# A change to a kernel

A Trainium2 kernel in raw Bass. Each change is traced through the code before it is run; then its result is given, and at the end why.

## The inputs

From the reference program:

~~~python
kernel_name = 'mk_conv_seq_d2_conv_nhwc256_87b617'
~~~

The reference program's inputs, by name, type and shape:

~~~text
x: float32 [4, 64, 64, 256]
L0_conv_norm_g: float32 [256]
L0_conv_norm_b: float32 [256]
L0_conv_in_proj_W: float32 [256, 768]
L0_conv_fwd_xproj_W: float32 [384, 64]
L0_conv_fwd_dt_W: float32 [48, 384]
L0_conv_fwd_dt_b: float32 [384]
L0_conv_fwd_A_log: float32 [384, 8]
L0_conv_fwd_D: float32 [384]
L0_conv_bwd_xproj_W: float32 [384, 64]
L0_conv_bwd_dt_W: float32 [48, 384]
L0_conv_bwd_dt_b: float32 [384]
L0_conv_bwd_A_log: float32 [384, 8]
L0_conv_bwd_D: float32 [384]
L0_conv_dw_kernel: float32 [3, 3, 1, 384]
L0_conv_pw_W: float32 [384, 384]
L0_conv_gate: float32 [384]
L0_conv_out_W: float32 [384, 256]
L0_conv_norm2_g: float32 [256]
L0_conv_norm2_b: float32 [256]
L0_conv_fuse_W1: float32 [256, 512]
L0_conv_fuse_b1: float32 [512]
L0_conv_fuse_W2: float32 [512, 256]
L0_conv_fuse_b2: float32 [256]
L1_conv_Wf: float32 [256, 32]
L1_conv_bf: float32 [32]
L1_conv_Wg: float32 [256, 32]
L1_conv_bg: float32 [32]
L1_conv_Wh: float32 [256, 256]
L1_conv_bh: float32 [256]
L1_conv_Wo: float32 [256, 256]
L1_conv_bo: float32 [256]
L1_conv_gamma: float32 [1]
~~~

## The kernel

This version passes the check below. Parts that the changes do not touch are left out, as marked.

~~~python
from contextlib import ExitStack
import concourse.bass as bass
from concourse import mybir
ALU = mybir.AluOpType
ACT = mybir.ActivationFunctionType
AX = mybir.AxisListType
F32 = mybir.dt.float32
F32R = mybir.dt.float32r
P = 128
B, H, W, C = 4, 64, 64, 256
INNER = 384
STATES = 8
RANK = 48
CK = C // 8
EPS = 1e-5
KB = C // P
CB = INNER // P
TOK = 512
TILES = B * H * W // TOK
PER_IMAGE = H * W // TOK
ROWS = TOK // W
# ... lines 22 to 49 left out
QUARTERS = 4
# ... lines 51 to 61 left out
FRONT_BANKS, BACK_BANKS, STATE_BANKS = 3, 2, 3
# ... lines 63 to 87 left out
def exact(k):
    return isinstance(k, int)
# ... lines 90 to 98 left out
    it = iteration_of(tile, step)
# ... lines 100 to 107 left out
    it = iteration_of(tile, step)
    begun = begun_in(it)
    same = [s for s in begun[:begun.index(step)] if BANK_OF[s] == BANK_OF[step]]
# ... lines 111 to 114 left out
    before = begun_in(it - 1) if exact(it) else begun_in(it)
# ... lines 116 to 122 left out
    same = [s for s in BACK_JOBS if s.startswith(BY_DVE) == dve]
# ... lines 124 to 133 left out
    first, here = 0, {}
    for step, n in counts:
# ... lines 136 to 142 left out
def layer0(nc, keep, x, w, f_d, g_d, v_d, xres_d):
    ctx = ExitStack()
    with ctx:
        def sb(name, shape, dt=F32):
            return ctx.enter_context(nc.sbuf_tensor(name, shape, dt))
        def sem(name):
            return ctx.enter_context(nc.semaphore(name))
        gamma_sb = keep["gamma"]
        ident, ones = keep["ident"], keep["ones"]
# ... lines 152 to 161 left out
        value_w = sb("value_w", [P, KB, C])
        conv_w = over("conv_w", "keys", 3072, [CB, 9, CK])
        eye = sb("eye", [P, CK])
        n_cols = 4 * KB + 3 * CB + 4 + KB
        col = sb("col", [P, n_cols])
        at = iter(range(n_cols))
# ... lines 168 to 170 left out
        bh_c = [next(at) for _ in range(KB)]
        mix = sb("mix", [P, 4, CB])
        diag = sb("mix_diag", [P, 2, CB, P])
        fg_bias = sb("fg_bias", [P, 1])
        in_bias = sb("in_bias", [P, 2 * CB])
        proj_bias = sb("proj_bias", [P, 1])
        mixed_bias = sb("mixed_bias", [P, CB])
        halo_bias = sb("halo_bias", [P, CB, 2 * TILES])
        eps = sb("eps", [P, 1])
        rates = over("rates", "values_high", 0, [2, STATES, INNER])
        bias_row = sb("bias_row", [64 + RANK, 2 * INNER + C], F32R)
        dtb_row = bias_row[:, 0:2 * INNER].rearrange("p (d c) -> p d c", d=2)
        b2_row = bias_row[:, 2 * INNER:]
        two = sb("two", [64 + RANK, P], F32R)
        taps = sb("taps", [P, CB, 9])
        edge = sb("edge", [P, 2 * TILES])
        res_bc = keep["res_bc"]
# ... lines 188 to 193 left out
        xp = sb("xp", [P, 2, CB, ROWS + 2, W + 2])
# ... lines 195 to 214 left out
        hid = sb("hid", [P, 2 * KB, TOK])
        h2 = hid[:, 0:2, :].rearrange("p i (t c) -> p (i t) c", t=2)
        v_st = hid[:, :, :].bitcast(F32R).rearrange("p (i t) c -> p i t c", i=2)
        fg_hi = sb("fg_hi", [P, TOK], F32R)
        fg_lo = sb("fg_lo", [P, TOK], F32R)
        psF = [ctx.enter_context(nc.psum_tensor(f"psF{i}", [P, 512], F32)) for i in range(FRONT_BANKS)]
# ... lines 221 to 226 stand in the diff
        bias_ok = sem("bias_ok")
        bias_raw = dt[0:66, 0, 0, 0:3, :].rearrange("p t c -> p (t c)")[:, 0:2 * INNER + C]
        x_tok = x.rearrange("b (j wr dr) (wc dc) c -> (b j) dr dc wr wc c", wr=ROWS // 2, dr=2, dc=2)
        x_row = x.rearrange("b h w c -> (b h) w c")
        def load_front(sp, f):
# ... lines 232 to 234 left out
            below = B * H - 1 if f == TILES - 1 else ROWS * f + ROWS
# ... lines 236 to 249 left out
        rates_ok = sem("rates_ok")
# ... lines 251 to 265 left out
        res_stored = sem("res_stored")
        apart = sem("apart")
        conv_begun = sem("conv_begun")
        early_full = sem("early_full")
        early_out = sem("early_out")
# ... lines 271 to 276 stand in the diff
            here = {"front": (1,), "noback": (0, 1), "all": (-1, 0, 1), "tail": (-1, 0), "back": (-1,)}[part]
            for step, at in map(target, order):
                if at in here:
                    yield step, k + at, at
        def iterations(body):
            body(-1, 1, "front")
            body(0, 0, "noback")
            for k in range(1, TILES - 1):
                body(k, k % 2, "all")
            body(TILES - 1, 1, "tail")
# ... lines 287 to 289 left out
        def _(sp):
            load_back(sp, 0)
            def load_next_maxima():
                sp.wait_ge(front_full, front_job(TILES - 1, "z2"))
                sp.wait_ge(fg_stored, 96 * PER_IMAGE)
                sp.dma_start(keep["queries"][0:SPLIT, :].bitcast(F32), g_d[0]).then_inc(keep["queries_loaded"], 16)
                for j in range(PER_IMAGE):
                    sp.dma_start(keep["keys_max"][0:SPLIT, j, :].bitcast(F32), f_d[j]).then_inc(keep["part_loaded"][j], 16)
            def load_next_values():
                sp.wait_ge(state_ok, TILE_OPS * TILES)
                sp.wait_ge(arg_ok, CHAINS * TILES)
                sp.wait_ge(front_full, front_job(TILES - 1, "pw2"))
                sp.wait_ge(v_stored, 32 * PER_IMAGE)
                for j in range(PER_IMAGE):
                    sp.dma_start(keep["keys"][0:SPLIT, j, :].bitcast(F32), f_d[j]).then_inc(keep["kv_loaded"][j], 16)
                    for name, c0 in (("values_high", 0), ("values_low", C)):
                        sp.dma_start(keep[name][:, j * T:j * T + T, :].bitcast(F32), v_d[j, :, :, c0:c0 + C]).then_inc(keep["kv_loaded"][j], 16)
            def body(k, par, part):
                g = k - 1
                if part in ("all", "front", "noback") and not (exact(k) and k + 2 > TILES - 1):
                    sp.wait_ge(front_full, front_job(k + 1, "xnth"))
# ... lines 311 to 335 left out
        def _(pe):
            def turn(out, in_):
                return pe.transpose(out, in_, ident[:, :])
            def front(step, f, par):
# ... lines 340 to 353 left out
                elif kind == "xnth":
                    for kb in range(KB):
                        mm = turn(bank[:, kb * P:(kb + 1) * P], xf[:, T, kb * P:(kb + 1) * P])
                elif kind in ("inx", "z", "proj"):
                    if kind == "inx":
                        cb, dr = int(i) // 2, int(i) % 2
                        outs, src = bank[:, 0:TOK // 2 + W], xnt[:, :, dr, :]
                        wts = in_w[:, :, cb * P:(cb + 1) * P]
                    else:
                        outs = bank[:, :].rearrange("p (h n) -> p h n", h=2)
                        src = xnt[:, :, :, 0:TOK // 2]
# ... lines 365 to 368 left out
                    for kb in range(KB):
                        mm = pe.matmul(outs, wts[:, kb, :], src[:, kb], start=kb == 0, stop=kb == KB - 1)
                elif kind == "bct":
                    pe.wait_ge(front_out, front_job(f, "proj"))
                    for t in range(T):
                        mm = turn(bank[:, t * P:(t + 1) * P], proj_sb[:, t * P:(t + 1) * P])
                elif kind == "conv":
# ... lines 376 to 385 left out
                    for dx in range(3):
                        for cb in range(CB):
                            out = psF[front_bank(f, f"conv{cb}")][:, :].rearrange("p (r w) -> p r w", r=ROWS)
                            for i in range(QUARTERS):
                                r0, o0 = CK * i, CK * ((i + cb) % QUARTERS)
                                mm = pe.matmul(out[o0:o0 + CK], conv_w[r0:r0 + CK, cb, 3 * dy + dx, :],
                                               xp[r0:r0 + CK, par, cb, dy:dy + ROWS, dx:dx + W],
                                               start=dy == 0 and dx == 0, stop=dy == 2 and dx == 2)
                    if dy == 2:
                        mm.then_inc(front_full, CB)
                    return
                elif kind == "pw":
                    if i == "0":
                        pe.wait_ge(front_out, front_job(f, "conv2"))
                    for cb in range(CB):
                        mm = pe.matmul(bank[:, :], pw_w[:, cb, int(i) * P:int(i) * P + P], conv_sb[:, cb, :],
                                       start=cb == 0, stop=cb == CB - 1)
                elif step.startswith("dt"):
# ... lines 404 to 408 left out
                    if f == 0:
                        pe.wait_ge(loaded, 16 * n_loads)
                        pe.wait_ge(bias_ok, 4)
                    banks = [psF[front_bank(f, f"dt{d}{t}")] for d in "fb"]
                    for d in range(2):
                        r0 = 64 * d
                        pe.matmul(banks[d][:, 0:INNER], proj_sb[r0:r0 + RANK, t * P:(t + 1) * P],
                                  dt_w[r0:r0 + RANK, :], start=True, stop=False)
                    for d in range(2):
                        r0 = 64 * d
                        mm = pe.matmul(banks[d][:, 0:INNER], two[r0:r0 + RANK, :], dtb_row[r0:r0 + RANK, d, :],
                                       start=False, stop=True)
                    mm.then_inc(front_full, 2)
                    return
                elif kind == "xk":
                    pe.wait_ge(front_out, front_job(f, f"inx{2 * int(i) + 1}"))
# ... lines 425 to 430 stand in the diff
                bank = psB[at % BACK_BANKS]
# ... lines 432 to 438 stand in the diff
                if kind == "yt":
                    pe.wait_ge(front_out, front_job(g, f"pw{i}"))
                    pe.matmul(bank[:, :], diag[:, 0, i, :], gel[:, i, :], start=True, stop=False)
                    for dr in range(2):
                        src = xp[:, par, i, 1 + dr:dr + ROWS:2, 1:W + 1].rearrange("p wr (wc dc) -> p dc wr wc", dc=2)
                        pe.matmul(bank[:, dr * 256:(dr + 1) * 256], diag[:, 1, i, :], src, start=False, stop=False)
# ... lines 445 to 447 left out
                    for t in range(T):
                        mm = pe.matmul(bank[:, t * P:(t + 1) * P], y_tok[:, par, t, i * P:(i + 1) * P], ident[:, :],
                                       start=False, stop=t == T - 1)
                elif kind == "out":
                    if i == 0:
                        pe.wait_ge(back_dve, emptied(g, "yt2")[1])
                    for t in range(2):
                        for cb in range(CB):
                            t4 = 2 * i + t
                            mm = pe.matmul(bank[:, t * C:(t + 1) * C], y_ch[:, cb, t4 * P:(t4 + 1) * P],
                                           out_w[:, cb, :], start=cb == 0, stop=cb == CB - 1)
                elif kind == "h2t":
                    if i == 0:
                        pe.wait_ge(norm2_ok, g + 1)
                    for t in range(T):
                        mm = turn(bank[:, t * P:(t + 1) * P], h2[:, t, i * P:(i + 1) * P])
                elif kind == "w1":
                    if i == 0:
                        pe.wait_ge(back_act, emptied(g, "h2t1")[1])
                    for kb in range(KB):
                        mm = pe.matmul(bank[:, :], w1[:, kb, i * P:(i + 1) * P], xt[:, kb, :],
                                       start=kb == 0, stop=kb == KB - 1)
                elif kind == "w2":
                    if i == 0:
                        pe.wait_ge(back_act, emptied(g, "w13")[1])
                    for t in range(2):
# ... lines 474 to 477 left out
                        mm = pe.matmul(bank[:, t * C:(t + 1) * C], two[:, :], b2_row, start=False, stop=True)
                elif kind == "x1t":
                    if i == 0:
                        pe.wait_ge(back_dve, emptied(g, "w21")[1])
                    for t in range(T):
                        mm = turn(bank[:, t * P:(t + 1) * P], xb[:, t, i * P:(i + 1) * P])
                elif kind == "fg":
                    if i == 0:
                        pe.wait_ge(back_act, emptied(g, "x1t1")[1])
                    for kb in range(KB):
                        mm = pe.matmul(bank[0:2 * CK, :], fg_w[:, kb, :], xt[:, kb, :],
                                       start=kb == 0, stop=kb == KB - 1)
                elif kind == "v":
                    for t in range(2):
                        for kb in range(KB):
                            t4 = 2 * i + t
                            mm = pe.matmul(bank[:, t * C:(t + 1) * C], xt[:, kb, t4 * P:(t4 + 1) * P],
                                           value_w[:, kb, :], start=kb == 0, stop=kb == KB - 1)
                mm.then_inc(back_full, 1)
            def early_max(r):
                if r == 0:
                    pe.wait_ge(keep["queries_loaded"], 16)
                if r < PER_IMAGE:
                    pe.wait_ge(keep["part_loaded"][r], 16)
                if r < FRONT_BANKS:
                    pe.wait_ge(front_out, front_job(TILES - 1, "pw2"))
                else:
                    pe.wait_ge(early_out, r - FRONT_BANKS + 1)
                qt, j = r // PER_IMAGE, r % PER_IMAGE
                pe.matmul(psF[r % FRONT_BANKS][:, :], keep["queries"][0:SPLIT, qt * P:(qt + 1) * P],
                          keep["keys_max"][0:SPLIT, j, :], start=True, stop=True).then_inc(early_full, 1)
            def body(k, par, part):
                for step, tile, at in steps(PE_ORDER, k, part):
# ... lines 511 to 520 stand in the diff
            tables = []
            def table(name):
                if tables[-1:] != [name]:
                    act.preload_act_table_set(name)
                    tables.append(name)
            def front(step, f, par):
                if f == 0 and step in ("ln1_std", "ln1_norm"):
                    return
                if step == "ln1_std":
                    table("natural_log_exp_and_others")
                    act.wait_ge(stats1_ok, 3 * f + 2)
                    nc.scalar.activation(std1[:, :, :], mv1[:, :, 1:2], ACT.Ln, bias=eps[:, :]).then_inc(log1_ok, 1)
                    act.wait_ge(log1_ok, f + 1)
                    nc.scalar.activation(std1[:, :, :], std1[:, :, :], ACT.Exp, scale=-0.5).then_inc(std1_ok, 1)
# ... lines 535 to 555 left out
                elif job.startswith("inx"):
# ... lines 557 to 561 left out
                    dst = xp[:, par, cb, 1 + dr:dr + ROWS:2, 1:W + 1].rearrange("p wr (wc dc) -> p dc wr wc", dc=2)
# ... lines 563 to 569 left out
                elif job == "bct":
                    if not (exact(f) and f < 2):
                        act.wait_ge(state_ok, TILE_OPS * (f - 1))
                    src = bank[:, :].rearrange("p (t d r) -> p t d r", t=T, d=2)[:, :, :, RANK:RANK + 2 * STATES]
                    last = nc.scalar.activation(bc[:, par, :, :, :], src, ACT.Copy)
                elif job.startswith("conv"):
                    for dr in range(2):
                        src = bank[:, :].rearrange("p (wr dr wc dc) -> p dr dc wr wc", dr=2, dc=2, wr=ROWS // 2)
# ... lines 578 to 717 left out
        def _(dve):
# ... lines 719 to 789 left out
            def states(k, par, slot, j):
# ... lines 791 to 800 left out
                for q, op in part_of_slot(slot, j):
# ... lines 802 to 804 left out
                    if op == "p1":
# ... lines 806 to 813 left out
                        nc.vector.scalar_tensor_tensor(s_t, u[:, d, t0, :], scalar(q, t0, "b"), s_t,
                                                       ALU.mult, ALU.mult).then_inc(state_ok, 1)
                    elif kind == "m":
                        done(q, "y2")
                        nc.vector.scalar_tensor_tensor(s_t, s_t, scalar(q, t, "c"), dec[:, q % RING, T - 2, :],
                                                       ALU.mult, ALU.mult).then_inc(state_ok, 1)
                    elif kind == "z" and q in OWN_AT:
                        done(q, "m3")
                        dve.wait_ge(u_mul, multiplied(k, 1, T - 1))
                        nc.vector.scalar_tensor_tensor(dec[:, q % RING, T - 2, :], u[:, 1, t, :],
                                                       direct[:, par, t // (T - 1), 1, :], s_t,
                                                       ALU.mult, ALU.add).then_inc(state_ok, 1)
                    elif kind == "z":
                        done(q, "y2")
                        nc.vector.scalar_tensor_tensor(dec[:, q % RING, T - 2, :], s_t, scalar(q, t, "c"),
                                                       dec[:, q % RING, T - 2, :], ALU.mult,
                                                       ALU.mult).then_inc(state_ok, 1)
                    elif kind == "p":
                        done(q, "y1")
                        dve.wait_ge(exp_ok, 2 * (CHAINS * k + q) + 2)
                        nc.vector.tensor_tensor(s_t, s_t, dec[:, q % RING, step - 1, :],
                                                ALU.mult).then_inc(state_ok, 1)
                    elif kind == "s":
                        done(q, f"p{step}")
                        nc.vector.scalar_tensor_tensor(s_t, u[:, d, t, :], scalar(q, t, "b"), s_t,
                                                       ALU.mult, ALU.add).then_inc(state_ok, 1)
                    else:
                        y_t = y_tok[:, par, t, :]
                        done(q, f"s{step}")
                        if q == 0:
                            nc.vector.tensor_scalar(y_t, s_t, scalar(q, t, "c"), None, ALU.mult).then_inc(state_ok, 1)
                        else:
# ... lines 846 to 856 stand in the diff
                                                       ALU.mult)
                for kind in range(2):
                    for cb in range(CB):
                        last = nc.vector.tensor_scalar(diag[:, kind, cb, :], ident[:, :], mix[:, 1 + kind, cb:cb + 1],
                                                       None, ALU.mult)
                last.then_inc(taps_ok, 1)
            def early_reduce(r):
                dve.wait_ge(early_full, r + 1)
                qt, j = r // PER_IMAGE, r % PER_IMAGE
                nc.vector.tensor_reduce(keep["part_max"][:, qt, j:j + 1], psF[r % FRONT_BANKS][:, :], AX.X,
                                        ALU.max).then_inc(early_out, 1)
            def body(k, par, part):
                own_bank = None
                for step, tile, at in steps(DVE_ORDER, k, part):
                    if part == "back":
                        for r in EARLY_DVE.get(step, []):
                            early_reduce(r)
                    if step.startswith("st"):
                        states(k, par, int(step[2:]) // PIECES, int(step[2:]) % PIECES)
                        own_bank = psS[int(step[2:]) // PIECES % STATE_BANKS]
                    elif is_back(step) or step.startswith("ln2"):
                        back(step, tile, 1 - par, own_bank)
                    else:
# ... lines 880 to 895 stand in the diff
        xproj_raw = m["xt"][:, 0, 0:CB * P].rearrange("p (cb n) -> p cb n", cb=CB)
        xproj_g = m["xt"][:, 1, 0:KB * P].rearrange("p (kb n) -> p kb n", kb=KB)
# ... lines 898 to 913 stand in the diff
        zeroed = sem("zeroed")
        split_done, split_done_dve = sem("split_done"), sem("split_done_dve")
        def channels(v):
            return v.rearrange("(b p) -> p b", p=P)
# ... lines 918 to 925 stand in the diff
            (bo_bc, w["bo"].partition_broadcast(P)),
            (m["gamma_sb"][:, :], w["gamma"].partition_broadcast(P)),
        ]
        for i, (weight, bias) in enumerate((("Wf", "bf"), ("Wg", "bg"))):
            loads.append((m["fg_w"][:, :, i * CK:(i + 1) * CK], rows(w[weight])))
            loads.append((m["fg_bias"][i * CK:(i + 1) * CK, 0:1], w[bias].rearrange("(p o) -> p o", o=1)))
        for cb in range(CB):
            for i in range(QUARTERS):
                o0, c0 = CK * ((i + cb) % QUARTERS), cb * P + CK * i
                loads.append((m["pw_w"][o0:o0 + CK, cb, :], w["pw_W"][c0:c0 + CK, :]))
        vectors = []
        for c, v in ((m["g1_c"], w["norm_g"]), (m["b1_c"], w["norm_b"]), (m["gate_c"], w["gate"]),
                     (m["bh_c"], w["bh"]), (m["df_c"], w["fwd_D"]), (m["db_c"], w["bwd_D"]),
                     (m["g2_c"], w["norm2_g"]), (m["b2_c"], w["norm2_b"]), (m["fb1_c"], w["fuse_b1"])):
            vectors.append((col[:, c[0]:c[-1] + 1], channels(v)))
        biases = []
        for d, v in enumerate((w["fwd_dt_b"], w["bwd_dt_b"])):
            for r0 in (0, 64):
                biases.append((bias_raw[r0:r0 + 2, d * INNER:(d + 1) * INNER], v.partition_broadcast(2)))
        biases.append((bias_raw[0:2, 2 * INNER:], w["fuse_b2"].partition_broadcast(2)))
        dw = w["dw_kernel"].rearrange("kh kw o (cb p) -> cb p (kh kw o)", p=P)
# ... lines 947 to 953 stand in the diff
                for d, v in enumerate((w["fwd_A_log"], w["bwd_A_log"])):
                    sp.dma_start(m["y_tok"][64 * d:64 * d + 1, :, :, :].rearrange("p a t c -> p (a t c)"),
                                 v.rearrange("c n -> (c n)").partition_broadcast(1)).then_inc(m["rates_loaded"], 16)
                for dst, src in loads[:FIRST_LOADS]:
                    sp.dma_start(dst, src).then_inc(loaded_first, 16)
# ... lines 959 to 975 stand in the diff
                nc.gpsimd.memset(m["two"][0:2, :].bitcast(F32), 1.0).then_inc(zeroed, 1)
# ... lines 977 to 1061 stand in the diff
                last.then_inc(split_done, 1)
# ... lines 1063 to 1073 stand in the diff
                last.then_inc(stats1_ok, 1)
                dve.wait_ge(stats1_ok, 1)
# ... lines 1076 to 1130 stand in the diff
MAX_STEPS = 26
MAX_AT = {}
for _r in range(KEYS):
    MAX_AT.setdefault(_r * MAX_STEPS // KEYS, []).append(_r)
MAX_REDUCE, MAX_SPREAD, MAX_ROWS = MAX_STEPS, MAX_STEPS + 2, MAX_STEPS + 2
AHEAD = 2
DEPTH = 4
SUMS_AT, TURN_AT = 2, (4, 6)
RES_AT = (4, 8, 12, 16)
def layer1(nc, keep, f_d, g_d, v_d, xres_d, out):
    ctx = ExitStack()
    with ctx:
        def sb(name, shape, dt=F32):
            return ctx.enter_context(nc.sbuf_tensor(name, shape, dt))
        def ps(name):
            return ctx.enter_context(nc.psum_tensor(name, [P, 512], F32))
        def sem(name):
            return ctx.enter_context(nc.semaphore(name))
        ident, ones, gamma_sb = keep["ident"], keep["ones"], keep["gamma"]
# ... lines 1150 to 1189 left out
        res_ok = sem("res_ok")
# ... lines 1191 to 1223 left out
                        nc.gpsimd.tensor_tensor(res[:, par, qt, :], res[:, par, qt, :], keep["res_bc"][:, :],
                                                ALU.add).then_inc(res_ok, 1)
# ... lines 1226 to 1488 left out
def build(nc, x, w, out):
# ... lines 1490 to 1493 left out
    with ExitStack() as ctx:
        keep = {
            "ident": ctx.enter_context(nc.sbuf_tensor("ident", [P, P], F32)),
            "ones": ctx.enter_context(nc.sbuf_tensor("ones", [P, P], F32)),
            "gamma": ctx.enter_context(nc.sbuf_tensor("gamma_sb", [P, 1], F32)),
            "res_bc": ctx.enter_context(nc.sbuf_tensor("res_bc", [P, C], F32)),
            "queries": ctx.enter_context(nc.sbuf_tensor("queries", [P, TOK], F32R)),
            "part_max": ctx.enter_context(nc.sbuf_tensor("part_max", [P, T, PER_IMAGE], F32)),
            "queries_loaded": ctx.enter_context(nc.semaphore("queries_loaded")),
            "part_loaded": [ctx.enter_context(nc.semaphore(f"part_loaded{j}")) for j in range(PER_IMAGE)],
            "kv_loaded": [ctx.enter_context(nc.semaphore(f"kv_loaded{j}")) for j in range(PER_IMAGE)],
            "const_ok": ctx.enter_context(nc.semaphore("const_ok")),
# ... lines 1506 to 1510 left out
        ctx.enter_context(nc.sbuf_tensor("space", [P, sum(sizes) // 4], F32))
# ... lines 1512 to 1536 left out
~~~

## The check

Each version is built for the chip and then run in the instruction-level simulator with its race detector on. The run must end, and the outputs must be finite and agree with the reference within bounds. A version can fail by a data race, a semaphore race, a deadlock, NaN or inf, wrong values, a read of memory that it has not written, or a refusal by the build. The simulator fills memory that was never written with NaN and refuses most reads of bytes that still belong to an earlier tile.

## Change 1, to the kernel above

~~~diff
--- before.py
+++ after.py
@@ -221,6 +221,10 @@
         psB = [ctx.enter_context(nc.psum_tensor(f"psB{i}", [P, 512], F32)) for i in range(BACK_BANKS)]
         psS = [ctx.enter_context(nc.psum_tensor(f"psS{i}", [P, 512], F32)) for i in range(STATE_BANKS)]
         rates_loaded = sem("rates_loaded")
+        hid_t_full = sem("hid_t_full")
+        hid_t_ok = sem("hid_t_ok")
+        value_full = sem("value_full")
+        value_ok = sem("value_ok")
         x_loaded = sem("x_loaded")
         xb_loaded = sem("xb_loaded")
         taps_ok = sem("taps_ok")
@@ -271,6 +275,8 @@
         loaded = sem("loaded")
         bias_loaded = sem("bias_loaded")
         res_ok = sem("res_ok")
+        wh, wo, wh_t = (hid[:, i, :].rearrange("p (b c) -> p b c", b=KB) for i in range(3))
+        bh_rep = hid[:, 3, 0:KB * P].rearrange("p (b c) -> p b c", b=KB)
         bo_bc = hid[:, 3, KB * P:KB * P + C]
         n_loads = prepare(nc, w, locals())
         def steps(order, k, part):
@@ -425,6 +431,20 @@
                     for t in range(T):
                         mm = turn(bank[:, t * P:(t + 1) * P], x_ch[:, int(i), t * P:(t + 1) * P])
                 mm.then_inc(front_full, 1)
+            def turn_value_weights():
+                for jb in range(KB):
+                    for cb in range(KB):
+                        mm = turn(psB[0][:, (jb * KB + cb) * P:(jb * KB + cb + 1) * P], wh[:, cb, jb * P:(jb + 1) * P])
+                mm.then_inc(hid_t_full, 1)
+            def join_value_weights():
+                pe.wait_ge(hid_t_ok, 1)
+                for cb in range(KB):
+                    for jb in range(KB):
+                        pe.matmul(psB[1][:, cb * C:(cb + 1) * C], wh_t[:, jb, cb * P:(cb + 1) * P], wo[:, jb, :],
+                                  start=jb == 0, stop=jb == KB - 1)
+                for jb in range(KB):
+                    mm = pe.matmul(psB[0][:, 0:C], bh_rep[:, jb, :], wo[:, jb, :], start=jb == 0, stop=jb == KB - 1)
+                mm.then_inc(value_full, 1)
             def back(step, g, par):
                 kind, i = step[:-1], int(step[-1])
                 at = BACK_JOBS.index(step)
@@ -432,7 +452,9 @@
                 if at >= BACK_BANKS:
                     dve, n = emptied(g, BACK_JOBS[at - BACK_BANKS])
                     pe.wait_ge(back_dve if dve else back_act, n)
-                elif not (exact(g) and g == 0):
+                elif exact(g) and g == 0:
+                    pe.wait_ge(value_ok, 1)
+                else:
                     last = max(j for j in range(len(BACK_JOBS)) if j % BACK_BANKS == at % BACK_BANKS)
                     dve, n = emptied(g - 1, BACK_JOBS[last])
                     pe.wait_ge(back_dve if dve else back_act, n)
@@ -511,10 +533,14 @@
                     if part == "back":
                         for r in EARLY_PE.get(step, []):
                             early_max(r)
+                    if part == "noback" and step == "xnt0":
+                        join_value_weights()
                     if is_back(step):
                         back(step, tile, 1 - par)
                     else:
                         front(step, tile, 1 - par if at == 1 else par)
+                    if part == "front" and step == "xnth":
+                        turn_value_weights()
             iterations(body)
         @block.scalar
         def _(act):
@@ -846,11 +872,43 @@
                             y_before(q, step)
                             nc.vector.scalar_tensor_tensor(y_t, s_t, scalar(q, t, "c"), y_t,
                                                            ALU.mult, ALU.add).then_inc(state_ok, 1)
+            def finish_bias_rows():
+                parts = [(bias_row[r0:r0 + 2, 0:n], bias_raw[r0:r0 + 2, 0:n], r0)
+                         for r0, n in ((0, 2 * INNER + C), (64, 2 * INNER))]
+                dve.wait_ge(bias_loaded, 16 * 5)
+                for row, raw, r0 in parts:
+                    last = nc.vector.tensor_copy(row, raw)
+                last.then_inc(bias_ok, 1)
+                dve.wait_ge(bias_ok, 1)
+                for row, raw, r0 in parts:
+                    last = nc.vector.tensor_tensor(raw, raw, row.bitcast(F32), ALU.subtract)
+                last.then_inc(bias_ok, 1)
+                dve.wait_ge(bias_ok, 2)
+                for row, raw, r0 in parts:
+                    last = nc.vector.tensor_scalar(raw, raw, ident[r0:r0 + 2, r0 + 1:r0 + 2], None, ALU.mult)
+                last.then_inc(bias_ok, 1)
+                dve.wait_ge(bias_ok, 3)
+                for row, raw, r0 in parts:
+                    last = nc.vector.scalar_tensor_tensor(row, row.bitcast(F32), ident[r0:r0 + 2, r0:r0 + 1], raw,
+                                                          ALU.mult, ALU.add)
+                last.then_inc(bias_ok, 1)
+            def copy_hidden_weights():
+                dve.wait_ge(hid_t_full, 1)
+                nc.vector.tensor_copy(wh_t[:, :, :].rearrange("p b c -> p (b c)"), psB[0][:, :])
+                for jb in range(KB):
+                    c = bh_c[jb]
+                    last = nc.vector.tensor_scalar(bh_rep[:, jb, :], ones[:, :], col[:, c:c + 1], None, ALU.mult)
+                last.then_inc(hid_t_ok, 1)
+            def copy_value_weights():
+                dve.wait_ge(value_full, 1)
+                nc.vector.tensor_copy(value_w[:, :, :].rearrange("p b c -> p (b c)"), psB[1][:, :])
+                nc.vector.tensor_tensor(res_bc[:, :], psB[0][:, 0:C], bo_bc, ALU.add).then_inc(res_ok, 1)
+                dve.wait_ge(res_ok, 1)
+                nc.vector.tensor_scalar(res_bc[:, :], res_bc[:, :], gamma_sb[:, 0:1], None, ALU.mult).then_inc(value_ok, 1)
             def finish_weights():
+                finish_bias_rows()
+                copy_hidden_weights()
                 dve.wait_ge(loaded, 16 * n_loads)
-                nc.vector.tensor_tensor(keep["res_bc"][:, :], keep["res_bc"][:, :], bo_bc, ALU.add).then_inc(res_ok, 1)
-                dve.wait_ge(res_ok, 1)
-                nc.vector.tensor_scalar(keep["res_bc"][:, :], keep["res_bc"][:, :], gamma_sb[:, 0:1], None, ALU.mult)
                 for cb in range(CB):
                     for tap in range(9):
                         last = nc.vector.tensor_scalar(conv_w[:, cb, tap, :], eye[:, :], taps[:, cb, tap:tap + 1], None,
@@ -880,16 +938,18 @@
                         front(step, tile, 1 - par if at == 1 else par, own_bank)
                     if tile == 0 and step == "ln1_shift":
                         finish_weights()
+                    if part == "noback" and step == "st24":
+                        copy_value_weights()
             iterations(body)
-FIRST_LOADS, FIRST_VECTORS = 5, 6
+RATES_AHEAD = 2
+FIRST_LOADS, FIRST_VECTORS = 3, 2
+NEXT_LOADS, NEXT_VECTORS = 5, 6
 def prepare(nc, w, m):
     ctx = ExitStack()
     with ctx:
         def sem(name):
             return ctx.enter_context(nc.semaphore(name))
-        wh, wo, wh_t = (m["hid"][:, i, :].rearrange("p (b c) -> p b c", b=KB) for i in range(3))
-        bh_rep = m["hid"][:, 3, 0:KB * P].rearrange("p (b c) -> p b c", b=KB)
-        bo_bc = m["bo_bc"]
+        wh, wo, bo_bc = m["wh"], m["wo"], m["bo_bc"]
         in_raw = m["gel"][:, :, :].rearrange("p cb n -> p (cb n)").rearrange("p (kb n) -> p kb n", kb=KB)
         in_g = m["q_sb"][:, :, :].rearrange("p cb n -> p (cb n)").rearrange("p (kb n) -> p kb n", kb=KB)
         in_gt = m["x_win"][:, 0:CB, 0:KB * P]
@@ -898,16 +958,18 @@
         col, mix = m["col"], m["mix"]
         bias_raw = m["bias_raw"]
         ident, ones = m["ident"], m["ones"]
-        ps, psB, psD = m["psF"], m["psB"], m["psS"]
+        psB, psD = m["psB"], m["psS"]
         loaded, bias_loaded = m["loaded"], m["bias_loaded"]
         x_loaded, stats1_ok, std1_ok, log1_ok = m["x_loaded"], m["stats1_ok"], m["std1_ok"], m["log1_ok"]
         rates_ok, bias_ok = m["rates_ok"], m["bias_ok"]
         a_rows = m["y_tok"][:, :, :, :].rearrange("p a t c -> p (a t c)").rearrange("p (c n) -> p n c", n=STATES)
-        rate_banks = (m["psS"][0], m["psS"][1], m["psS"][2], m["psB"][1])
+        rate_banks = (m["psS"][2], m["psF"][0], m["psF"][1], m["psF"][2])
         xf, stats1, mv1, std1, shift1 = m["xf"], m["stats1"], m["mv1"], m["std1"], m["shift1"]
         rates_made = sem("rates_made")
         loaded_first = sem("loaded_first")
+        loaded_next = sem("loaded_next")
         built = sem("built")
+        ones_ok = sem("ones_ok")
         act_ok = sem("act_ok")
         dve_ok = sem("dve_ok")
         pe_ok = sem("pe_ok")
@@ -918,8 +980,9 @@
         def rows(v):
             return v.rearrange("(b p) n -> p b n", p=P)
         loads = [
-            (in_raw, rows(w["in_proj_W"])), (wh[:, :, :], rows(w["Wh"])), (wo[:, :, :], rows(w["Wo"])),
+            (in_raw, rows(w["in_proj_W"])),
             (xproj_raw[:, :, 0:64], rows(w["fwd_xproj_W"])), (xproj_raw[:, :, 64:128], rows(w["bwd_xproj_W"])),
+            (wh[:, :, :], rows(w["Wh"])), (wo[:, :, :], rows(w["Wo"])),
             (m["dt_w"][0:RANK, :], w["fwd_dt_W"]), (m["dt_w"][64:64 + RANK, :], w["bwd_dt_W"]),
             (m["out_w"][:, :, :], rows(w["out_W"])),
             (m["w1"][:, :, :], rows(w["fuse_W1"])), (m["w2"][:, :, :], rows(w["fuse_W2"])),
@@ -947,7 +1010,8 @@
         for cb in range(CB):
             vectors.append((m["taps"][:, cb, :], dw[cb]))
         n_first = FIRST_LOADS + FIRST_VECTORS
-        n_loads = len(loads) + len(vectors) - n_first
+        n_next = NEXT_LOADS + NEXT_VECTORS - n_first
+        n_loads = len(loads) + len(vectors) - n_first - n_next
         with nc.Block() as block:
             @block.sync
             def _(sp):
@@ -959,17 +1023,28 @@
                 for dst, src in vectors[:FIRST_VECTORS]:
                     sp.dma_start(dst, src, allow_slow_non_contiguous=True).then_inc(loaded_first, 16)
                 m["load_front"](sp, 0)
+                for dst, src in vectors[FIRST_VECTORS:NEXT_VECTORS]:
+                    sp.dma_start(dst, src, allow_slow_non_contiguous=True).then_inc(loaded_next, 16)
+                for dst, src in loads[FIRST_LOADS:NEXT_LOADS]:
+                    sp.dma_start(dst, src).then_inc(loaded_next, 16)
                 for dst, src in biases:
                     sp.dma_start(dst, src).then_inc(bias_loaded, 16)
-                for dst, src in loads[FIRST_LOADS:]:
+                for dst, src in loads[NEXT_LOADS:]:
                     sp.dma_start(dst, src).then_inc(loaded, 16)
-                for dst, src in vectors[FIRST_VECTORS:]:
+                for dst, src in vectors[NEXT_VECTORS:]:
                     sp.dma_start(dst, src, allow_slow_non_contiguous=True).then_inc(loaded, 16)
-                sp.wait_ge(loaded_first, 16 * n_first)
+                sp.wait_ge(loaded_next, 16 * n_next)
             @block.gpsimd
             def _(pool):
+                nc.gpsimd.memset(ones[:, :], 1.0).then_inc(ones_ok, 1)
                 nc.gpsimd.memset(ident[:, :], 0.0).then_inc(built, 1)
-                nc.gpsimd.memset(ones[:, :], 1.0)
+                nc.gpsimd.memset(m["eps"][:, :], EPS)
+                nc.gpsimd.memset(m["edge"][:, :], 1.0).then_inc(built, 1)
+                pool.wait_ge(built, 2)
+                nc.gpsimd.affine_select(out=ident[:, :], in_=ident[:, :], compare_op=ALU.not_equal, fill=1.0,
+                                        base=0, pattern=[[-1, P]], channel_multiplier=1).then_inc(built, 1)
+                nc.gpsimd.memset(m["edge"][:, 0:2 * TILES:2 * PER_IMAGE], 0.0)
+                nc.gpsimd.memset(m["edge"][:, 2 * PER_IMAGE - 1:2 * TILES:2 * PER_IMAGE], 0.0).then_inc(built, 1)
                 nc.gpsimd.memset(m["two"][:, :].bitcast(F32), 0.0).then_inc(zeroed, 1)
                 nc.gpsimd.memset(m["bias_row"][:, :].bitcast(F32), 0.0).then_inc(zeroed, 1)
                 pool.wait_ge(zeroed, 2)
@@ -977,85 +1052,72 @@
                 pool.wait_ge(zeroed, 3)
                 nc.gpsimd.memset(m["two"][64:66, :].bitcast(F32), 1.0).then_inc(zeroed, 1)
                 pool.wait_ge(zeroed, 4)
-                nc.gpsimd.memset(m["eps"][:, :], EPS)
-                nc.gpsimd.memset(m["edge"][:, :], 1.0)
-                nc.gpsimd.memset(m["xp"][:, :, :, :, :], 0.0).then_inc(built, 1)
-                pool.wait_ge(built, 2)
-                nc.gpsimd.affine_select(out=ident[:, :], in_=ident[:, :], compare_op=ALU.not_equal, fill=1.0,
-                                        base=0, pattern=[[-1, P]], channel_multiplier=1).then_inc(built, 1)
-                nc.gpsimd.memset(m["edge"][:, 0:2 * TILES:2 * PER_IMAGE], 0.0)
-                nc.gpsimd.memset(m["edge"][:, 2 * PER_IMAGE - 1:2 * TILES:2 * PER_IMAGE], 0.0).then_inc(built, 1)
+                nc.gpsimd.memset(m["xp"][:, :, :, :, :], 0.0)
             @block.scalar
             def _(act):
                 act.preload_act_table_set("natural_log_exp_and_others")
-                for i in range(2 * STATES):
-                    act.wait_ge(rates_made, i // 2 + 1)
-                    nc.scalar.activation(m["rates"][:, i % 2, i // 2, :], rate_banks[i % 4][:, 0:INNER],
-                                         ACT.Exp).then_inc(rates_ok, 1)
+                def spread_rates(first, end):
+                    for i in range(2 * first, 2 * end):
+                        act.wait_ge(rates_made, i // 2 + 1)
+                        nc.scalar.activation(m["rates"][:, i % 2, i // 2, :], rate_banks[i % 4][:, 0:INNER],
+                                             ACT.Exp).then_inc(rates_ok, 1)
+                spread_rates(0, RATES_AHEAD)
                 act.wait_ge(stats1_ok, 2)
                 act.wait_ge(built, 4)
                 nc.scalar.activation(std1[:, :, :], mv1[:, :, 1:2], ACT.Ln, bias=m["eps"][:, :]).then_inc(log1_ok, 1)
                 act.wait_ge(log1_ok, 1)
                 nc.scalar.activation(std1[:, :, :], std1[:, :, :], ACT.Exp, scale=-0.5).then_inc(std1_ok, 1)
+                spread_rates(RATES_AHEAD, RATES_AHEAD + 1)
                 act.wait_ge(stats1_ok, 3)
                 for i in range(T + 1):
                     last = nc.scalar.activation(xf[:, i, :], xf[:, i, :], ACT.Identity, scale=std1[:, i, :],
                                                 bias=shift1[:, i, :])
                 last.then_inc(m["norm1_ok"], 1)
-                act.wait_ge(loaded_first, 16 * n_first)
+                spread_rates(RATES_AHEAD + 1, STATES)
+                act.wait_ge(loaded_next, 16 * n_next)
                 g0, g1 = m["gate_c"][0], m["gate_c"][-1] + 1
                 nc.scalar.activation(mix[:, 0, :], col[:, g0:g1], ACT.Sigmoid)
                 nc.scalar.activation(mix[:, 1, :], col[:, g0:g1], ACT.Sigmoid, scale=-1.0).then_inc(act_ok, 1)
             @block.tensor
             def _(pe):
-                pe.wait_ge(built, 4)
+                def spread_rates(first, end):
+                    for n in range(first, end):
+                        if n > 1:
+                            pe.wait_ge(rates_ok, 2 * n - 2)
+                        for d in range(2):
+                            mm = pe.matmul(rate_banks[(2 * n + d) % 4][:, 0:INNER], ones[64 * d:64 * d + 1, :],
+                                           a_rows[64 * d:64 * d + 1, n, :], start=True, stop=True)
+                        mm.then_inc(rates_made, 1)
+                pe.wait_ge(ones_ok, 1)
                 pe.wait_ge(m["rates_loaded"], 32)
-                for n in range(STATES):
-                    if n > 1:
-                        pe.wait_ge(rates_ok, 2 * n - 2)
-                    for d in range(2):
-                        mm = pe.matmul(rate_banks[(2 * n + d) % 4][:, 0:INNER], ones[64 * d:64 * d + 1, :],
-                                       a_rows[64 * d:64 * d + 1, n, :], start=True, stop=True)
-                    mm.then_inc(rates_made, 1)
+                spread_rates(0, RATES_AHEAD)
                 pe.wait_ge(loaded_first, 16 * n_first)
-                for jb in range(KB):
-                    for cb in range(KB):
-                        mm = pe.transpose(ps[0][:, (jb * KB + cb) * P:(jb * KB + cb + 1) * P],
-                                          wh[:, cb, jb * P:(jb + 1) * P], ident[:, :])
-                mm.then_inc(pe_ok, 1)
-                pe.wait_ge(dve_ok, 1)
-                for cb in range(KB):
-                    for jb in range(KB):
-                        mm = pe.matmul(ps[1][:, cb * C:(cb + 1) * C], wh_t[:, jb, cb * P:(cb + 1) * P], wo[:, jb, :],
-                                       start=jb == 0, stop=jb == KB - 1)
-                for jb in range(KB):
-                    mm = pe.matmul(ps[2][:, 0:C], bh_rep[:, jb, :], wo[:, jb, :], start=jb == 0, stop=jb == KB - 1)
-                mm.then_inc(pe_ok, 1)
-                pe.wait_ge(split_done, 1)
-                pe.wait_ge(rates_ok, 2 * STATES)
                 for blk in range(2 * CB):
                     for kb in range(KB):
                         mm = pe.matmul(psB[0][:, blk:blk + 1], in_raw[:, kb, blk * P:(blk + 1) * P],
                                        col[:, m["b1_c"][kb]:m["b1_c"][kb] + 1], start=kb == 0, stop=kb == KB - 1)
+                pe.wait_ge(built, 4)
+                pe.wait_ge(split_done, 1)
                 for cb in range(CB):
                     for kb in range(KB):
                         at = (cb * KB + kb) * P
                         mm = pe.transpose(psD[at // TOK][:, at % TOK:at % TOK + P], in_g[:, kb, cb * P:(cb + 1) * P],
                                           ident[:, :])
                 mm.then_inc(pe_ok, 1)
+                spread_rates(RATES_AHEAD, RATES_AHEAD + 1)
                 pe.wait_ge(split_done, 2)
                 for kb in range(KB):
                     for cb in range(CB):
                         mm = pe.matmul(psB[1][:, kb * P:(kb + 1) * P], in_gt[:, cb, kb * P:(kb + 1) * P],
                                        xproj_raw[:, cb, :], start=cb == 0, stop=cb == CB - 1)
                 for cb in range(CB):
-                    mm = pe.matmul(psD[2][:, 0:1], xproj_raw[:, cb, :], m["in_bias"][:, cb:cb + 1],
+                    mm = pe.matmul(psD[0][:, 0:1], xproj_raw[:, cb, :], m["in_bias"][:, cb:cb + 1],
                                    start=cb == 0, stop=cb == CB - 1)
                 mm.then_inc(pe_ok, 1)
+                spread_rates(RATES_AHEAD + 1, STATES)
             @block.vector
             def _(dve):
                 dve.wait_ge(loaded_first, 16 * n_first)
-                dve.wait_ge(built, 4)
                 for kb in range(KB):
                     c = m["g1_c"][kb]
                     last = nc.vector.tensor_scalar(in_g[:, kb, :], in_raw[:, kb, :], col[:, c:c + 1], None, ALU.mult)
@@ -1063,11 +1125,9 @@
                 dve.wait_ge(split_done, 1)
                 nc.vector.tensor_copy(m["in_w"][:, :, :], in_g)
                 dve.wait_ge(pe_ok, 1)
-                nc.vector.tensor_copy(wh_t[:, :, :].rearrange("p b c -> p (b c)"), ps[0][:, :])
-                for jb in range(KB):
-                    c = m["bh_c"][jb]
-                    last = nc.vector.tensor_scalar(bh_rep[:, jb, :], ones[:, :], col[:, c:c + 1], None, ALU.mult)
-                last.then_inc(dve_ok, 1)
+                nc.vector.tensor_copy(m["in_bias"][:, :], psB[0][:, 0:2 * CB]).then_inc(split_done_dve, 1)
+                nc.vector.tensor_copy(in_gt[:, 0:2, :], psD[0][:, :].rearrange("p (cb n) -> p cb n", cb=2))
+                nc.vector.tensor_copy(in_gt[:, 2, :], psD[1][:, 0:KB * P]).then_inc(split_done, 1)
                 dve.wait_ge(x_loaded, 96)
                 for i in range(T + 1):
                     last = nc.vector.bn_stats(stats1[:, i, :], xf[:, i, :])
@@ -1076,55 +1136,28 @@
                 for i in range(T + 1):
                     last = nc.vector.bn_aggr(mv1[:, i, :], stats1[:, i, :])
                 last.then_inc(stats1_ok, 1)
-                bias_row = m["bias_row"]
-                parts = [(bias_row[r0:r0 + 2, 0:n], bias_raw[r0:r0 + 2, 0:n], r0)
-                         for r0, n in ((0, 2 * INNER + C), (64, 2 * INNER))]
-                dve.wait_ge(bias_loaded, 16 * len(biases))
-                dve.wait_ge(zeroed, 2)
-                for row, raw, r0 in parts:
-                    last = nc.vector.tensor_copy(row, raw)
-                last.then_inc(bias_ok, 1)
                 dve.wait_ge(stats1_ok, 2)
+                dve.wait_ge(split_done_dve, 1)
+                dve.wait_ge(built, 4)
+                for cb in range(CB):
+                    nc.vector.tensor_scalar(m["halo_bias"][:, cb, :], m["edge"][:, :], m["in_bias"][:, cb:cb + 1], None,
+                                            ALU.mult)
                 dve.wait_ge(std1_ok, 1)
                 nc.vector.scalar_tensor_tensor(shift1[:, :, :], mv1[:, :, 0:1], -1.0, std1[:, :, :],
                                                ALU.mult, ALU.mult).then_inc(stats1_ok, 1)
-                dve.wait_ge(bias_ok, 1)
-                for row, raw, r0 in parts:
-                    last = nc.vector.tensor_tensor(raw, raw, row.bitcast(F32), ALU.subtract)
-                last.then_inc(bias_ok, 1)
-                dve.wait_ge(bias_ok, 2)
-                for row, raw, r0 in parts:
-                    last = nc.vector.tensor_scalar(raw, raw, ident[r0:r0 + 2, r0 + 1:r0 + 2], None, ALU.mult)
-                last.then_inc(bias_ok, 1)
-                dve.wait_ge(bias_ok, 3)
-                for row, raw, r0 in parts:
-                    last = nc.vector.scalar_tensor_tensor(row, row.bitcast(F32), ident[r0:r0 + 2, r0:r0 + 1], raw,
-                                                          ALU.mult, ALU.add)
-                last.then_inc(bias_ok, 1)
-                dve.wait_ge(pe_ok, 3)
-                nc.vector.tensor_copy(m["in_bias"][:, :], psB[0][:, 0:2 * CB]).then_inc(split_done_dve, 1)
-                dve.wait_ge(split_done_dve, 1)
-                for cb in range(CB):
-                    nc.vector.tensor_scalar(m["halo_bias"][:, cb, :], m["edge"][:, :], m["in_bias"][:, cb:cb + 1], None,
-                                            ALU.mult)
-                nc.vector.tensor_copy(in_gt[:, 0:2, :], psD[0][:, :].rearrange("p (cb n) -> p cb n", cb=2))
-                nc.vector.tensor_copy(in_gt[:, 2, :], psD[1][:, 0:KB * P]).then_inc(split_done, 1)
-                dve.wait_ge(pe_ok, 4)
-                nc.vector.tensor_copy(m["proj_bias"][:, :], psD[2][:, 0:1])
+                nc.vector.tensor_reduce(m["eye"][:, :], ident[:, :].rearrange("p (i c) -> p c i", i=QUARTERS), AX.X,
+                                        ALU.add).then_inc(split_done_dve, 1)
+                dve.wait_ge(pe_ok, 2)
+                nc.vector.tensor_copy(m["proj_bias"][:, :], psD[0][:, 0:1])
                 xproj_ps = psB[1][:, 0:KB * P].rearrange("p (kb n) -> p kb n", kb=KB)
                 nc.vector.tensor_copy(m["xproj_w"][:, :, :], xproj_ps)
-                nc.vector.tensor_reduce(m["eye"][:, :], ident[:, :].rearrange("p (i c) -> p c i", i=QUARTERS), AX.X,
-                                        ALU.add).then_inc(split_done_dve, 1)
                 dve.wait_ge(act_ok, 1)
                 nc.vector.tensor_scalar(mix[:, 0, :], mix[:, 0, :], 0.5, None, ALU.mult)
                 f0, b0 = m["df_c"][0], m["db_c"][0]
                 nc.vector.tensor_tensor(mix[:, 3, :], col[:, f0:f0 + CB], col[:, b0:b0 + CB], ALU.add).then_inc(dve_ok, 1)
-                dve.wait_ge(dve_ok, 2)
-                nc.vector.tensor_tensor(mix[:, 2, :], mix[:, 3, :], mix[:, 0, :], ALU.mult).then_inc(split_done_dve, 1)
+                dve.wait_ge(dve_ok, 1)
+                nc.vector.tensor_tensor(mix[:, 2, :], mix[:, 3, :], mix[:, 0, :], ALU.mult)
                 nc.vector.tensor_tensor(m["mixed_bias"][:, :], m["in_bias"][:, 0:CB], mix[:, 0, :], ALU.mult)
-                dve.wait_ge(pe_ok, 2)
-                nc.vector.tensor_copy(m["value_w"][:, :, :].rearrange("p b c -> p (b c)"), ps[1][:, :])
-                nc.vector.tensor_copy(m["res_bc"][:, :], ps[2][:, 0:C])
     return n_loads
 KEYS = PER_IMAGE * T
 QT = TOK // P
~~~

### Trace

1. Hunks in order.
   - Four semaphores are added: `hid_t_full`, `hid_t_ok`, `value_full`, `value_ok`.
   - `wh`, `wo`, `wh_t`, `bh_rep` become views of `hid` in `layer0`.
   - PE gains `turn_value_weights` (psB[0]) and `join_value_weights` (psB[1], psB[0]).
   - `back` for g == 0 now waits on `value_ok`. Hooks are added at PE `xnth` (front) and `xnt0` (noback).
   - DVE gains `finish_bias_rows`, `copy_hidden_weights` and `copy_value_weights` (noback, `st24`), and the old `res_bc` work leaves `finish_weights`.
   - `prepare`: loads split in three (`loaded_first`, `loaded_next`, `loaded`), `rate_banks` becomes psS[2], psF[0..2], `ones_ok` is added, the pool order changes, the rates are cut into pieces on ACT and PE, and the DVE order is rebuilt.

2. Load counts. `FIRST_LOADS` 3 covers in_raw and two xproj; `FIRST_VECTORS` 2 covers g1 and b1, so n_first = 5. `loaded_next` receives vectors[2:6] (gate, bh, df, db) and loads[3:5] (wh, wo): 6 DMAs. n_next = 5 + 6 - 5 = 6, which matches. `loaded` gets the rest, total - 11, equal to `n_loads`. Biases: 4 in the loop plus 1 for fuse_b2 is 5, which agrees with `16 * 5`. Every wait is for the full total of its semaphore, so shared DMA increments cannot satisfy one early.

3. Pool order. built: ident memset 1, edge 2, wait 2, affine_select 3, second edge slice 4. A value of 4 needs both late increments. `eps` precedes the edge memset on the same queue. `ones` carries `ones_ok`, which PE awaits before its first rates matmul. The `xp` memset no longer increments anything. Nobody in `prepare` reads `xp`; the first user is in the next block. The old text likewise ended with uncounted writes (`value_w`, `res_bc`) consumed in the following block, though that alone proves nothing about pool; the separation is the end of `nc.Block()`, whose code is not printed. Block exit is taken as the ordering between blocks.

4. Rates. n=0 uses psS[2], psF[0]; n=1 uses psF[1], psF[2]. ACT `spread_rates(0, 2)` brings `rates_ok` to 4. n=2 reuses the first pair after `rates_ok` >= 2, satisfied by i=0,1. n=3 waits 4, n=7 waits 12: banks 2 and 3, last read at i=10,11, ordered. None of these banks meets psB[0], psB[1], psS[0] or psS[1].

5. PE and DVE in `prepare`. PE: six bias columns into psB[0] after `loaded_first`. Each column's two-step group closes before the next start clears the bank's bits, so no partial sum is lost. It reads in_raw and b1, both in the first set. Then `built` 4 and `split_done` 1, with six transposes: offsets 0..384 in psD[0], 512 and 640 in psD[1]. pe_ok = 1.
   DVE waits pe_ok 1, copies in_bias (`split_done_dve` 1), fills in_gt, and makes `split_done` 2. PE waits 2, then writes psB[1] and psD[0] column 0; the read of psD[0] has finished. in_bias was written earlier in the DVE queue, and the Trainium skill's PSUM page says the VectorE queue is strict FIFO. pe_ok = 2, on which DVE waits before reading both banks.

6. Does this ring of waits stall? ACT after rates 0,1 waits `stats1_ok` 2, which DVE raises after pe_ok 1 and x; PE gives pe_ok 1 before rates n=2. ACT then waits rates_made 3, which PE has issued. PE waits `split_done` 2, which DVE raised before its first wait on ACT (`std1_ok` 1). DVE then gives `stats1_ok` 3, ACT continues with 3..7, and PE matches. ACT `loaded_next` needs only SP. DVE `act_ok` comes last. The order is acyclic.

7. DVE tail. halo_bias needs edge (`built` 4) and in_bias (`split_done_dve` 1): both waits are printed. mix[3] gives `dve_ok` 1 and the wait is now 1, because the other increment was removed. pe_ok likewise now counts two in all, with waits 1 and 2. col df and db come from `loaded_next`, which DVE does not await itself; `act_ok` follows ACT's `act.wait_ge(loaded_next, 16 * n_next)`, so the chain holds.

8. Removed `dve.wait_ge(zeroed, 2)`. `bias_row` is zeroed by pool in `prepare`, where pool waits `zeroed` 4; the rows are now filled in the next block. `bias_raw` lies in `dt` and survives into the main block. Could ACT overwrite it first? Its dt output needs PE's dt job, which at f == 0 has `pe.wait_ge(bias_ok, 4)`; the fourth increment follows the last read of raw. Other writers of `dt` are in omitted lines. Each of the four stages of the split waits for its predecessor.

9. Hidden weights. wh is complete by the `loaded_next` waits. PE at front `xnth` transposes four 128-column blocks into psB[0] (0..511) and increments `hid_t_full`. DVE sits in `finish_weights` at tile 0 `ln1_shift` waiting for it. Does PE need DVE first? `xnth` should be the third front job (two KB blocks of xnt, then the halo); f == 0 norm was done in `prepare`. The orders themselves are left out. DVE copies wh_t to hid[2] and bh_rep to hid[3] 0..255, beside bo_bc at 256..511: no overlap.

10. Join. PE waits `hid_t_ok` 1, which follows the psB[0] read, so writing psB[0] again is ordered. psB[1]: cb=0 columns 0..255 finish before cb=1 starts. wh_t[:, jb, cb block] as stationary gives rows of Wh times Wo, the same arithmetic as the removed code. The bias product uses bh_rep, covered by `hid_t_ok`.

11. Copy at noback `st24`. DVE waits `value_full`, copies psB[1] to value_w, adds bo_bc (complete after the earlier `loaded` wait), waits `res_ok` 1, scales by gamma. `res_ok` still gets exactly one increment. Can PE fail to reach xnt0? Its join waits only `hid_t_ok`, raised in the front pass. Work preceding xnt0 in PE_ORDER is unprinted, but printed front waits name front_out and bias or load semaphores, none `st24`. Whether `st24` exists depends on DVE_ORDER, also left out.

12. Who overwrites psB or `hid` afterwards? `back` at g == 0, at 0 and 1, takes `pe.wait_ge(value_ok, 1)`; later jobs follow `emptied`. h2 and the fused hidden rows derive from those jobs, so their writes come after `value_ok`. value_w is read only by `v`, likewise later. For g > 0 the `else` branch equals the old one.

13. Names and legality. wh, wo, bo_bc, hid are locals before `prepare(nc, w, locals())`. hid[:, i, :] of 512 splits as 2 x 256, and bh_rep as 2 x 128. The DVE add has one PSUM input. No SBUF is added.

14. Weighing. Counts, bank reuse and value flow all close. The riskiest new access is the first back matmul into psB after the late weight join, closed by `pe.wait_ge(value_ok, 1)`. The remaining risk is a cycle hidden in the omitted step orders at `xnth` or `st24`. The forecast is a pass.

Verdict before the run: it passes the check (chance of passing: 85 in 100).

### Result

The version passed the check.

## Why change 1 passed

A near version failed with a data race:

~~~text
RaceCondition: Serialization hazard (Pool instruction with Q7 core 0 writing SBUF partitions 64-79 then Pool instruction with Q7 core 4 writing SBUF partitions 64-79): the earlier instruction is Pool instruction #16 and engine Pool is only synchronized with Pool instructions through #15 when the current instruction issues; two Q7 cores both reading, or both writing, the same 16 SBUF partitions at the same time can corrupt data and hang the Pool engine (seen on trn2 hardware). Make the Pool engine wait for the earlier instruction's completion before it issues the current one.
Earlier instruction:
[cut]
~~~

From that version to this one:

~~~diff
--- before.py
+++ after.py
@@ -1052,4 +1052,5 @@
                 pool.wait_ge(zeroed, 3)
                 nc.gpsimd.memset(m["two"][64:66, :].bitcast(F32), 1.0).then_inc(zeroed, 1)
+                pool.wait_ge(zeroed, 4)
                 nc.gpsimd.memset(m["xp"][:, :, :, :, :], 0.0)
             @block.scalar
~~~

The change rewrites the Pool order in `prepare`, and the near version breaks at its end. `nc.gpsimd.memset(m["two"][64:66, :].bitcast(F32), 1.0)` starts at partition 64, so Q7 core 0 serves the group 64-79. The next Pool instruction, `nc.gpsimd.memset(m["xp"][:, :, :, :, :], 0.0)`, starts at partition 0, so core 4 serves that group. Different cores reach the same 16 partitions although the two buffers are different.

The context line `pool.wait_ge(zeroed, 4)` survives between them. Each of the four `zeroed` increments comes from one memset, so 4 includes the completion of the one at 64.

The near version lacks exactly that line. Its message names core 0 and then core 4 writing partitions 64-79, with Pool synchronized only through #15 while the earlier instruction is #16. The buffer names are inferred from the one differing line. The start-64 memset itself is kept apart from the earlier full-height memsets of `two` and `bias_row`, where core 4 serves 64-79, already by `pool.wait_ge(zeroed, 2)`. The memset of `two[0:2]` that `pool.wait_ge(zeroed, 3)` adds touches only partitions 0 and 1. Removing either wait is not run.

The deciding rule, that two cores may not both write one group of 16 partitions at once, comes from the message. The Trainium skill's GPSIMD engine reference supports it in part: consecutive Pool instructions are not a barrier between Q7 cores.

On a chip. No chip run of this version is shown, and a pass in the simulator leaves that open.

The trace in hindsight. The forecast was right. Steps 2 to 7 recount correctly: 5, 6 and 5 DMAs, `built` 4, `pe_ok` 2, `dve_ok` 1.

The trace never tested the Pool queue for core overlap. Step 3 follows `built`, `eps`, `ones_ok` and the users of `xp` but compares no start partitions, and step 8 mentions that "pool waits `zeroed` 4" without saying what it protects. Step 14 names another access as the riskiest, so the line whose removal breaks a near version was not examined.

Step 3 assumed that block exit orders the `xp` memset. Steps 9 and 11 rested on left-out job orders. The pass settles for the simulator the doubt about a cycle at `xnth` or `st24`.

To carry over. When Pool instructions are reordered, compare the start partition of each with that of every earlier Pool instruction that no Pool wait or drain covers, even for different buffers.
